# Graph network: banded attention layers, edge messages and count-matrix aggregation layers

A Trainium2 kernel in raw Bass, and a series of changes to it. Each change is traced through the code, then its result is given.

The kernel first counts edges between tiles of 128 nodes and stores the count matrix in DRAM as fp32 (`c32_d`) and fp16 (`c16_d`). Four attention layers then stream fp32 count blocks through `cring`; the Vector engine forms weights, the tensor engine sums them, and senders are taken in bands of width `BAND` below each head's maximum score, with `normalize` dividing by the denominators in `num[0:r, t, :, D]`. An edge-message stage follows. After the third barrier, four passes multiply node features by the counts: SP loads 25 tiles per pass into five fp16 slots (`cnt`) or two fp32 slots (`cnt32`), as `dense_i` selects. `s_ring` tells `sums` that a tile has landed, and `s_ringf`, which starts at `RING` = 5, tells SP how many tiles have been used.

## The inputs

The reference program's inputs, by name, type and shape:

~~~text
x: float32 [3125, 64]
src: int32 [100000]
dst: int32 [100000]
edge_attr_64: float32 [100000, 64]
L0_gnn_Ws: float32 [4, 64, 256]
L0_gnn_attn_l: float32 [4, 4, 64]
L0_gnn_attn_r: float32 [4, 4, 64]
L0_gnn_gat_bias: float32 [4, 256]
L0_gnn_h_bias: float32 [64]
L1_gnn_msg_W1: float32 [192, 128]
L1_gnn_msg_b1: float32 [128]
L1_gnn_msg_W2: float32 [128, 64]
L1_gnn_msg_b2: float32 [64]
L1_gnn_node_W1: float32 [128, 128]
L1_gnn_node_b1: float32 [128]
L1_gnn_node_W2: float32 [128, 64]
L1_gnn_node_b2: float32 [64]
L1_gnn_ln_scale: float32 [64]
L1_gnn_ln_offset: float32 [64]
L2_gnn_Wl: float32 [3, 64, 64]
L2_gnn_Wr: float32 [3, 64, 64]
L2_gnn_b: float32 [3, 64]
L2_gnn_gamma: float32 [3, 64]
L2_gnn_beta: float32 [3, 64]
L2_gnn_Wp: float32 [64, 192]
L2_gnn_bp: float32 [64]
L3_gnn_W: float32 [64, 64]
L3_gnn_b: float32 [64]
~~~

## The kernel

This version passes the check below. Parts that the changes do not touch are left out, as marked.

~~~python
from contextlib import ExitStack
import numpy as np
import concourse.bass as bass
from concourse import mybir
from concourse.alu_op_type import AluOpType as ALU
f32 = mybir.dt.float32
bf16 = mybir.dt.bfloat16
f16 = mybir.dt.float16
i32 = mybir.dt.int32
ACT = mybir.ActivationFunctionType
AX = mybir.AxisListType
N, E, D = 3125, 100000, 64
P = 128
T = (N + P - 1) // P
NP = T * P
TAIL = N - (T - 1) * P
HEADS, L0, L2, HID = 4, 4, 3, 128
DA = D + 1
BANK = 512
EXACT = 2048
BIG = 1.0e30
CT = 7
NCC = CT * P
NCH = (E + P - 1) // P
FULL = E // P
LASTE = E - FULL * P
PADD = 1 << 15
WN = 8
NW = NP // WN
WPT = P // WN
KEYS = T * WN
RNG = 1024
OHR = 4
GW = [BANK] * (N // BANK) + [N % BANK]
NGR = len(GW)
BAND = 64.0
RC, PB = 7, 2
NBLKS = NGR * T
W_AT, E_AT, TR_AT, SC_AT = (2, 5, 8, 11), (4, 9, 14, 19), 16, 19
NORM_AT, MIN_AT = tuple(a + 3 for a in W_AT), tuple(a + 3 for a in E_AT)
GE = 4 * P
NGE = (NCH + 3) // 4
ZR = 4
RING = 5
PASSES = L2 + 1
def tiles_of(gi):
    return range(4 * gi, min(4 * gi + 4, T))
def build(nc, x_in, src_in, dst_in, attr_in, W0, al0, ar0, gb0, hb0, mW1, mb1, mW2, mb2, nW1, nb1,
          nW2, nb2, lnS, lnO, Wl2, Wr2, b2_, gam2, bet2, Wp2, bp2, W3, b3, out):
    ctx = ExitStack()
    with ctx:
        def sb(name, shape, dt=f32):
            return ctx.enter_context(nc.sbuf_tensor(name, shape, dt))
        def sem(name):
            return ctx.enter_context(nc.semaphore(name))
        def dram(name, shape, dt=f32):
            return nc.dram_tensor(name, shape, dt, kind="Internal").ap()
        c32_d = dram("c32_d", [T, P, NP])
        c16_d = dram("c16_d", [T, P, NP], f16)
        h_d = dram("h_d", [NP, D])
        invd_d = dram("invd_d", [NP])
        ident = sb("ident", [128, 128])
        ones16 = sb("ones16", [128, 2], f16)
        zeros16 = sb("zeros16", [P, BANK], f16)
        nid = sb("nid", [P, T])
        nid_i = sb("nid_i", [P, T], i32)
        dense_i = sb("dense_i", [1, 1], i32)
        dmax = sb("dmax", [P, 2])
        rng_f = sb("rng_f", [1, NW + 1])
        rng_g = sb("rng_g", [1, NW])
        rng = sb("rng", [1, NW], i32)
        mr_f = sb("mr_f", [1, 2, NGE], i32)
        mr_s = sb("mr_s", [1, 2, NGE], i32)
        mr_t = sb("mr_t", [1, NGE])
        mrng = sb("mrng", [1, NGE], i32)
        nb_i = sb("nb_i", [1, L0], i32)
        dT = sb("dT", [P, NCC])
        sT = sb("sT", [P, NCC], i32)
        deg = sb("deg", [P, T])
        odeg = sb("odeg", [P, T])
        dinv = sb("dinv", [P, T])
        invd = sb("invd", [P, T])
        x = sb("x", [P, T, D])
        h = sb("h", [P, T, D])
        stat = sb("stat", [P, T])
        std = sb("std", [P, T])
        rstd = sb("rstd", [P, T])
        W1b = sb("W1b", [D, HID])
        W1ca = sb("W1ca", [2 * D, HID])
        W2s = sb("W2s", [HID, D])
        b1c = sb("b1c", [HID, 1])
        b2b = sb("b2b", [P, D])
        nW1s = sb("nW1s", [128, HID])
        nW2s = sb("nW2s", [HID, D])
        nb1c = sb("nb1c", [HID, 1])
        nb2b = sb("nb2b", [P, D])
# ... lines 97 to 104 left out
        WX = sb("WX", [DA, L0, HEADS, DA])
        WL = sb("WL", [D, L0 + 1, 2 * HEADS])
# ... lines 107 to 109 left out
        AW = 37900
        arena = sb("arena", [128, AW])
        at = {}
        def share(part, parts, shape, dt=f32):
            n = int(np.prod(shape))
            words = n if dt in (f32, i32) else (n + 1) // 2
            lo = at.get(part, 0)
            at[part] = lo + words
            assert at[part] <= AW, (part, at[part])
            v = arena[0:parts, lo:lo + words]
            v = v if dt == f32 else v.bitcast(dt)[:, 0:n]
            names = ["a", "b", "c", "d"][:len(shape)]
            if len(shape) > 1:
                v = v.rearrange(f"p ({' '.join(names)}) -> p {' '.join(names)}", **dict(zip(names, shape)))
            return v
# ... lines 125 to 128 left out
        KT = share("build", P, [RNG])
# ... lines 130 to 143 left out
        G = share("gat", P, [T, HEADS, DA])
        num = share("gat", P, [T, HEADS, DA])
        Eb = share("gat", P, [2, HEADS, BANK])
        cring = share("gat", P, [RC, BANK])
# ... lines 148 to 171 left out
        nbf = share("gat", 1, [2 * HEADS])
        rec = share("gat", P, [HEADS])
        tmp = share("gat", P, [HEADS, DA])
        lamv = share("gat", P, [HEADS])
# ... lines 176 to 205 left out
        yT = share("late", D, [NP])
        cnt = share("late", P, [RING, NP], f16)
        cnt32 = cnt.rearrange("p r n -> p (r n)").bitcast(f32)[:, 0:2 * NP].rearrange("p (r n) -> p r n", r=2)
        tab = share("late", P, [T, D])
        assert at["late"] <= at["msg"]
        ps = ctx.enter_context(nc.psum_tensor("ps", [128, 8 * BANK], f32))
        def bank(b, parts=128, n=1):
            return ps[0:parts, b * BANK:(b + n) * BANK]
# ... lines 214 to 338 left out
        s_parts = sem("feature_parts_made")
        s_ring = [sem(f"counts_tile_landed{i}") for i in range(RING)]
        s_ringf = sem("counts_tile_used")
        s_aggp = sem("sums_in_psum")
        s_aggT = sem("layer_sums_copied")
# ... lines 344 to 349 left out
        s_xd = sem("layer_added_to_x")
        s_gate = sem("gates_passed_late")
        s_out = sem("output_ready")
        s_outst = sem("output_stored")
        def take(eng, sem_, n):
            eng.wait_ge(sem_, n).then_inc(sem_, -n)
        def wait_reg(eng, sem_, value, gate):
            eng.wait_ge(sem_, value).then_inc(gate, 1)
        def barrier(eng, k):
            eng.drain().then_inc(s_bar, 1)
            eng.wait_ge(s_bar, 5 * k)
        def is_dense(eng):
            return eng.value_load(dense_i[0:1, 0:1], min_val=0, max_val=1)
        def window(eng, w):
            both = eng.value_load(rng[0:1, bass.ds(w, 1)], min_val=1, max_val=NCC * RNG + NCC)
            return eng.snap(both // RNG), eng.snap(both % RNG)
        def edge_tiles(eng, g):
            both = eng.value_load(mrng[0:1, bass.ds(g, 1)], min_val=0, max_val=24 * 64 + 24)
            return eng.snap(both // 64), eng.snap(both % 64)
        def bands(eng, layer):
            return eng.value_load(nb_i[0:1, bass.ds(layer, 1)], min_val=1, max_val=1 << 20)
        def w_of(gi):
            return GW[gi]
        def rows_of(t):
            return TAIL if t == T - 1 else P
        block = ctx.enter_context(nc.Block())
        @block.sync
        def _(eng):
# ... lines 378 to 412 left out
                eng.dma_start(bpb[:, :], bp2.unsqueeze(0).to_broadcast([P, D])).then_inc(s_w2, 16)
                eng.dma_start(b3b[:, :], b3.unsqueeze(0).to_broadcast([P, D])).then_inc(s_w2, 16)
            def store_tile(t, b):
                take(eng, b_cA[b], 1)
                eng.dma_start(c32_d[:, :, bass.ds(t * P, P)].rearrange("b a d -> a b d"), c32s[:, b]).then_inc(b_st32[b], 16)
                take(eng, b_16b[b], 1)
                eng.dma_start(c16_d[:, :, bass.ds(t * P, P)].rearrange("b a d -> a b d"), c16s[:, b]).then_inc(b_st16[b], 16)
            with nc.allow_non_contiguous_dma("runs of a tile's receivers"):
                with eng.Fori(0, T // 2) as t2:
                    for b in range(2):
                        store_tile(t2 * 2 + b, b)
                for t in range(T // 2 * 2, T):
                    store_tile(t, t % 2)
            for b in range(2):
                eng.wait_ge(b_st32[b], 16)
                eng.wait_ge(b_st16[b], 16)
            barrier(eng, 1)
            def load_counts():
                for gi in range(NGR):
                    for t in range(T):
                        i = gi * T + t
                        eng.wait_ge(g_cfree, i + 1)
                        eng.dma_start(cring[:, i % RC, 0:w_of(gi)], c32_d[t, :, gi * BANK:gi * BANK + w_of(gi)])\
                           .then_inc(g_cl[i % RC], 16)
                take(eng, g_cfree, NBLKS)
            with eng.Fori(0, L0) as layer:
                load_counts()
                take(eng, g_nb["SP"], 1)
                count = bands(eng, layer)
                with eng.If(count > 1):
                    with eng.Fori(1, count):
                        load_counts()
            barrier(eng, 2)
            with nc.allow_non_contiguous_dma("rows of nodes"):
                eng.wait_ge(s_h, 2)
                eng.dma_start(h_d.rearrange("(t p) d -> p t d", p=P), h[:, :, :]).then_inc(m_hst, 16)
                eng.wait_ge(s_invd, 1)
                eng.dma_start(invd_d.rearrange("(t p) -> p t", p=P), invd[:, :]).then_inc(s_invst, 16)
                eng.wait_ge(s_invst, 16)
                eng.dma_start(invd_b, invd_d.unsqueeze(0).to_broadcast([128, NP])).then_inc(s_invb, 16)
                for g in range(NGE):
                    b = g % ZR
                    if g >= ZR:
                        eng.wait_ge(m_zfs, g - ZR + 1)
                        eng.wait_ge(m_dbf, g - ZR + 1)
                    lo, n = g * GE, min(E - g * GE, GE)
                    eng.dma_start(dstb[:, b, 0:n], dst_in[lo:lo + n].unsqueeze(0).to_broadcast([P, n])).then_inc(m_db[b], 16)
                    eng.dma_start(zin[:, b, 0:n // P, 0:D], attr_in[lo:lo + n // P * P, :].rearrange("(k p) d -> p k d", p=P))\
                       .then_inc(m_at[b], 16)
                    if n % P:
                        eng.dma_start(zin[0:n % P, b, n // P, 0:D], attr_in[lo + n // P * P:lo + n, :]).then_inc(m_at[b], 16)
            barrier(eng, 3)
            with eng.If(is_dense(eng) == 1):
                with eng.Fori(0, PASSES) as layer:
                    for t in range(T):
                        wait_reg(eng, s_ringf, layer * T + (t + 1), s_gate)
                        eng.dma_start(cnt[:, t % RING, :], c16_d[t, :, :]).then_inc(s_ring[t % RING], 16)
            with eng.If(is_dense(eng) == 0):
                with eng.Fori(0, PASSES) as layer:
                    for t in range(T):
                        wait_reg(eng, s_ringf, layer * T + (t + RING - 1), s_gate)
                        eng.dma_start(cnt32[:, t % 2, :], c32_d[t, :, :]).then_inc(s_ring[t % 2], 16)
            eng.wait_ge(s_out, 1)
            with nc.allow_non_contiguous_dma("rows of nodes"):
                eng.dma_start(out[0:(T - 1) * P, :].rearrange("(t p) d -> p t d", p=P), x[:, 0:T - 1, :]).then_inc(s_outst, 16)
            eng.dma_start(out[(T - 1) * P:N, :], x[0:TAIL, T - 1, :]).then_inc(s_outst, 16)
            eng.wait_ge(s_outst, 32)
        @block.gpsimd
        def _(eng):
            eng.memset(ds_i[:, 0, CT - 1, :], PADD)
            eng.memset(ds_i[:, 1, CT - 1, :], 0)
            eng.memset(x[:, T - 1, :], 0.0)
            eng.drain().then_inc(s_epad, 1)
            eng.memset(ident[:, :], 0.0)
            eng.memset(ones16[:, :], 1.0)
            eng.memset(zeros16[:, :], 0.0)
            eng.iota(iota_wi[:, :], pattern=[[WN, NW + 1]], base=0, channel_multiplier=0)
            eng.iota(nid_i[:, :], pattern=[[P, T]], base=0, channel_multiplier=1)
            eng.drain()
            eng.affine_select(out=ident[:, :], in_=ident[:, :], compare_op=ALU.not_equal, fill=1.0,
                              base=0, pattern=[[-1, 128]], channel_multiplier=1)
            eng.tensor_copy(iota_w[:, :], iota_wi[:, :])
            eng.tensor_copy(nid[:, :], nid_i[:, :])
            eng.drain()
            eng.iota(iota_wi[:, 0:NW], pattern=[[BANK, NW]], base=0, channel_multiplier=0)
            eng.drain()
            eng.tensor_copy(wofs[:, :], iota_wi[:, 0:NW])
            eng.drain()
            eng.iota(iota_wi[:, 0:KEYS], pattern=[[1, KEYS]], base=0, channel_multiplier=0)
            eng.drain()
            eng.tensor_copy(iota_k[:, :], iota_wi[:, 0:KEYS])
            eng.tensor_copy(iota_h[:, :], iota_wi[:, 0:P])
            eng.drain().then_inc(s_const, 1)
            eng.wait_ge(s_rng, 1)
            eng.memset(osum, 0.0)
            eng.drain()
            eng.sem_inc(b_st16[0], 16)
            eng.sem_inc(b_st16[1], 16)
            eng.sem_inc(b_deg[0], 1)
            eng.sem_inc(b_deg[1], 1)
            def cast_tile(b):
                take(eng, b_cB[b], 1)
                take(eng, b_st16[b], 16)
                take(eng, b_deg[b], 1)
                eng.tensor_copy(c16s[:, b], c32s[:, b]).then_inc(b_16a[b], 1)
                eng.tensor_tensor(osum, osum, c32s[:, b], ALU.add)
                eng.drain().then_inc(b_16b[b], 1)
                eng.sem_inc(b_pool[b], 1)
            with eng.Fori(0, T // 2):
                for b in range(2):
                    cast_tile(b)
            for t in range(T // 2 * 2, T):
                cast_tile(t % 2)
            eng.wait_ge(s_bad, 1)
            eng.partition_all_reduce(dmax[:, 1:2], dmax[:, 0:1], P, bass.bass_isa.ReduceOp.max)
            eng.drain().then_inc(s_dmax, 1)
            barrier(eng, 1)
            def stationary_rows(rows):
                take(eng, g_gq, 1)
                for c in range(1, T // 5):
                    j = slice(5 * c, 5 * c + 5)
                    eng.tensor_tensor(G[:, j, :, 0:D], rows[:, j, :].unsqueeze(2).to_broadcast([P, 5, HEADS, D]),
                                      gm[:, j, :].unsqueeze(3).to_broadcast([P, 5, HEADS, D]), ALU.mult).then_inc(g_g, 1)
# ... lines 536 to 551 left out
            for g in range(NGE):
# ... lines 553 to 555 left out
                for k in range(4):
                    eng.indirect_dma_start(out=zin[:, b, k, D:2 * D], out_offset=None, in_=h_d,
                                           in_offset=bass.IndirectOffsetOnAxis(ap=sT[:, 4 * g + k:4 * g + k + 1], axis=0))\
                       .then_inc(m_ld[b], 16)
            barrier(eng, 3)
        @block.scalar
        def _(eng):
            def deviations(k):
                eng.wait_ge(s_var, k)
                eng.activation(std[:, :], stat[:, :], ACT.Sqrt).then_inc(s_std, 1)
# ... lines 566 to 569 left out
            def window_pair(t16, b, wp):
                take(eng, b_win[wp % 2], 1)
                eng.activation(c32s[:, b, :, wp * 2 * WN:(wp + 1) * 2 * WN].rearrange("p b (k d) -> p k b d", k=2),
                               win_ps[wp % 2].rearrange("p (k b d) -> p k b d", k=2, b=T), ACT.Copy)\
                   .then_inc(b_wfree[wp % 2], 1)
            def evict_tile(b):
                take(eng, b_st32[b], 16)
                take(eng, b_pool[b], 1)
                for wp in range(WPT // 2):
                    window_pair(None, b, wp)
                eng.drain().then_inc(b_cA[b], 1)
                eng.sem_inc(b_cB[b], 1)
# ... lines 582 to 591 left out
            def keep_transpose(gi):
                w = len(tiles_of(gi)) * P
                eng.activation(hTn[:, gi * BANK:gi * BANK + w], tr_ps[0:D, 0:w], ACT.Copy).then_inc(g_htn, 1)
            def start_layer(layer):
                eng.activation(hT, hTn, ACT.Copy)
                for hh in range(HEADS):
                    eng.activation(WRr[:, hh, :],
                                   WL[:, bass.ds(layer, 1), HEADS + hh:HEADS + hh + 1].rearrange("p o c -> p (o c)")
                                   .to_broadcast([D, P]), ACT.Copy)
                eng.drain().then_inc(g_hT, 1)
            def rectify(gi, hh):
                eng.wait_ge(g_ec, gi * HEADS + hh + 1)
                eng.activation(Eb[:, gi % 2, hh, 0:w_of(gi)], Eb[:, gi % 2, hh, 0:w_of(gi)], ACT.Exp, scale=0.8).then_inc(g_eb, 1)
            def keep_sums(gi):
                for hh in range(HEADS):
                    eng.wait_ge(g_acc, 2 * gi + (2 if hh == 3 else 1))
                    eng.activation(accS[:, hh, 0:w_of(gi)], acc_ps[hh][0:DA, 0:w_of(gi)], ACT.Copy).then_inc(g_af, 1)
            def keep_tile(t, first):
                r = rows_of(t)
                eng.wait_ge(g_hn, t + 1)
                kept = num[0:r, t] if first else tmp[0:r]
                eng.activation(kept, hn_ps[0:r].rearrange("p (h d) -> p h d", h=HEADS), ACT.Copy).then_inc(g_num, 1)
                if not first:
                    take(eng, g_df, 1)
                    eng.activation(ff, df, ACT.Exp).then_inc(g_ff, 1)
# ... lines 617 to 664 left out
            def keep_edges(q):
                take(eng, m_zt, 1)
                eng.activation(zT[:, q, :], zt_ps[q], ACT.Copy).then_inc(m_zT, 1)
            def edge_group(u, last):
                if not last:
                    keep_edges((u + 1) % 2)
                take(eng, m_hid, 1)
                eng.activation(hidT[:, u % 2, :], hid_ps[u % 2], ACT.Relu, bias=b1c[:, 0:1]).then_inc(m_hT, 1)
# ... lines 673 to 703 left out
        def _(eng):
# ... lines 705 to 727 left out
                        def visit(c, start):
                            take(eng, b_made, 1)
                            slot = eng.snap((c + w) % OHR)
                            eng.matmul(to, hi1h[:, bass.ds(slot, 1), :].rearrange("p o c -> p (o c)"),
                                       key1h[:, bass.ds(slot, 1), :].rearrange("p o c -> p (o c)"), start=start, stop=True,
                                       skip_group_check=True).then_inc(b_free, 1)
# ... lines 734 to 738 left out
            def degrees(t, b):
                take(eng, b_16a[b], 1)
                for i in range(T):
                    last = eng.matmul(deg_ps[:, t:t + 1] if isinstance(t, int) else deg_ps[:, bass.ds(t, 1)],
                                      c16s[:, b, i, :], ones16[:, 0:1], start=(i == 0), stop=(i == T - 1),
                                      skip_group_check=True)
                last.then_inc(b_deg[b], 1)
# ... lines 746 to 755 left out
            def transpose_new(gi):
                for j, t in enumerate(tiles_of(gi)):
                    last = eng.transpose(tr_ps[0:D, j * P:(j + 1) * P], hnew[:, t, :], ident[:, :])
                last.then_inc(g_tr, 1)
            def scores(gi, wl):
                eng.wait_ge(g_htn, gi + 1)
                for t in tiles_of(gi):
                    last = eng.matmul(sc_ps[:, t, :], hTn[:, t * P:(t + 1) * P], wl, start=True, stop=True)
                if gi == NGR - 1:
                    last.then_inc(g_sc, 1)
            def spread_receivers(gi, hh, to):
                eng.matmul(to[:, 0:w_of(gi)], WRr[:, hh, :], hT[:, gi * BANK:gi * BANK + w_of(gi)], start=True, stop=True)\
                   .then_inc(g_ep, 1)
# ... lines 769 to 864 left out
            def transpose_edges(it, u):
                q = u % 2
                n = it + 1
                end = isinstance(it, int) and it * ZR + u == NGE - 1
                wait_reg(eng, m_ld[u], n * 64, m_gate)
                wait_reg(eng, m_at[u], n * 16 + (16 if end and LASTE else 0), m_gate)
                for k in range(4):
                    last = eng.transpose(zt_ps[q][:, k * P:(k + 1) * P], zin[:, u, k, :], ident[:, :])
                last.then_inc(m_zt, 1)
# ... lines 874 to 877 left out
                def parts(t, hot, part):
                    return eng.matmul(hid_ps[q], Bp[:, part, bass.ds(t, 1), :].rearrange("p o f -> p (o f)"), ohT[:, hot, :],
                                      start=(part == 0 and hot < 2), stop=False, skip_group_check=True)
# ... lines 881 to 907 left out
            def messages(u):
                q = u % 2
                take(eng, m_hT, 1)
                for k in range(4):
                    last = eng.matmul(msg_ps[:, k * D:(k + 1) * D], hidT[:, q, k * P:(k + 1) * P], W2s[:, :],
                                      start=True, stop=True)
                last.then_inc(m_msg, 1)
            def edge_group(it, u, begin=False, last=False):
                if not last:
                    transpose_edges(it + (1 if u == ZR - 1 else 0), (u + 1) % ZR)
                hidden(it, u)
                if not begin:
                    scatter(it - (1 if u == 0 else 0), (u - 1) % ZR)
                messages(u)
# ... lines 922 to 947 left out
            def transpose_features(k):
                eng.wait_ge(s_h, 2 + k)
                for t in range(T):
                    last = eng.transpose(tiles_ps[0:D, t, :], h[:, t, :], ident[:, :])
                last.then_inc(s_trall, 1)
                eng.wait_ge(s_hTc, k)
            def sums(k):
                wait_reg(eng, s_parts, k + 1, s_gate)
                with eng.If(is_dense(eng) == 1):
                    for g in range(0, N, BANK):
                        w = min(BANK, N - g)
                        eng.matmul(allT_ps[:, g:g + w], hp12[:, 0, :], zeros16[:, 0:w], start=True, stop=False,
                                   skip_group_check=True)
                    with eng.Fori(0, T // RING) as r:
                        for b in range(RING):
                            wait_reg(eng, s_ring[b], (k * (T // RING) + r + 1) * 16, s_gate)
                            for part in (hp12, hp3):
                                lhs = part[:, bass.ds(r * RING + b, 1), :].rearrange("p o c -> p (o c)")
                                for g in range(0, N, BANK):
                                    w = min(BANK, N - g)
                                    last = eng.matmul(allT_ps[:, g:g + w], lhs, cnt[:, b, g:g + w], start=False,
                                                      stop=False, skip_group_check=True)
                            last.then_inc(s_ringf, 1)
                    for g in range(0, N, BANK):
                        w = min(BANK, N - g)
# ... lines 973 to 975 left out
                with eng.If(is_dense(eng) == 0):
                    for t in range(T):
                        n = T // 2 + (T % 2 if t % 2 == 0 else 0)
                        wait_reg(eng, s_ring[t % 2], (k * n + (t // 2 + 1)) * 16, s_gate)
                        for g in range(0, N, BANK):
                            w = min(BANK, N - g)
                            last = eng.matmul(allT_ps[0:D, g:g + w], tab[:, t, :], cnt32[:, t % 2, g:g + w],
                                              start=(t == 0), stop=(t == T - 1))
                        last.then_inc(s_ringf, 1)
                    eng.drain().then_inc(s_aggp, 1)
                wait_reg(eng, s_aggT, k + 1, s_gate)
            transpose_features(1)
            with eng.Fori(0, L2) as layer:
# ... lines 989 to 993 left out
                last.then_inc(s_y, 1)
                wait_reg(eng, s_hTall, layer + 1, s_gate)
                for t in range(T):
                    last = eng.matmul(tiles_ps[:, t, :], hTall[:, t * P:(t + 1) * P], iw[:, :], start=True, stop=True)
                last.then_inc(s_back, 1)
                wait_reg(eng, s_xd, layer + 1, s_gate)
            transpose_features(2)
            for t in range(T):
# ... lines 1002 to 1010 left out
        def _(eng):
            V = nc.vector
            def normed(k, inp, outp, relu, xc, sq):
                V.tensor_reduce(stat[:, :], inp[:, :, :], AX.X, ALU.add)
                V.drain()
                V.tensor_scalar(stat[:, :], stat[:, :], 1.0 / D, None, ALU.mult)
                V.drain()
                V.tensor_tensor(xc, inp[:, :, :], stat[:, :].unsqueeze(2).to_broadcast([P, T, D]), ALU.subtract)
# ... lines 1019 to 1024 left out
                eng.wait_ge(s_std, k)
                V.reciprocal(rstd[:, :], std[:, :])
                V.drain()
                V.tensor_tensor(sq, xc, rstd[:, :].unsqueeze(2).to_broadcast([P, T, D]), ALU.mult)
                V.drain()
                if relu:
                    V.tensor_scalar(outp, sq, 0.0, None, ALU.max)
                else:
                    V.tensor_copy(outp, sq)
                V.drain()
            eng.wait_ge(s_edges, 16 * 6)
            V.tensor_scalar(bits_i[:, 0], ds_i[:, 0], 3, None, ALU.logical_shift_right)
            V.tensor_scalar(bits_i[:, 1], ds_i[:, 0], WN - 1, None, ALU.bitwise_and)
            V.tensor_scalar(bits_i[:, 2], ds_i[:, 1], 7, None, ALU.logical_shift_right)
            V.tensor_scalar(bits_i[:, 3], ds_i[:, 1], P - 1, None, ALU.bitwise_and)
            V.tensor_copy(edge_f[:, 2], ds_i[:, 0])
            V.tensor_copy(edge_f[:, 3], ds_i[:, 1])
# ... lines 1042 to 1048 left out
            for i in range(CT):
                V.tensor_scalar(ind[:, i, :], iota_w, edge_f[:, 2, i, P - 1:P], None, ALU.is_gt)
            V.drain().then_inc(s_ind, 1)
            eng.wait_ge(s_keyp, 1)
# ... lines 1053 to 1071 left out
            V.drain()
            V.scalar_tensor_tensor(rng_g[:, :], rng_f[:, 0:NW], float(RNG), rng_f[:, 1:NW + 1], ALU.mult, ALU.add)
            V.tensor_scalar(mr_s[:, :, :], mr_f[:, :, :], 7, None, ALU.logical_shift_right)
            V.drain()
            V.tensor_scalar(rng[:, :], rng_g[:, :], 1.0, None, ALU.add)
            V.tensor_scalar(mr_t[:, :], mr_s[:, 1, :], float(T - 1), None, ALU.min)
            V.drain()
            V.scalar_tensor_tensor(mrng[:, :], mr_s[:, 0, :], 64.0, mr_t[:, :], ALU.mult, ALU.add)
            V.drain().then_inc(s_rng, 1)
            eng.wait_ge(s_x, 32)
            eng.wait_ge(s_keyc, 4)
            normed(1, x, h[:, :, :], True, c32s[:, 0, :, 0:D], c32s[:, 1, :, 0:D])
            def count_tile(t):
                for k in range(WPT):
                    w = t * WPT + k
                    lo, hi = window(eng, w)
                    with eng.Fori(lo, hi) as c:
                        take(eng, b_free, 1)
                        slot = eng.snap((c + w) % OHR)
                        V.tensor_scalar(hi1h[:, bass.ds(slot, 1), :].rearrange("p o c -> p (o c)"), iota_h,
                                        hiT[:, bass.ds(c, 1)], None, ALU.is_equal)
                        V.tensor_scalar(key1h[:, bass.ds(slot, 1), :].rearrange("p o c -> p (o c)"), iota_k,
                                        wofs[:, bass.ds(w, 1)], KT[:, bass.ds(c, 1)], ALU.add, ALU.is_equal).then_inc(b_made, 1)
            with eng.Fori(0, T) as t:
                count_tile(t)
            eng.wait_ge(s_deg, 1)
            V.tensor_copy(deg[:, :], deg_ps)
            V.drain()
            V.tensor_reduce(dmax[:, 0:1], deg[:, :], AX.X, ALU.max)
            V.drain().then_inc(s_bad, 1)
            eng.wait_ge(s_dmax, 1)
            V.tensor_reduce(odeg[:, :], osum, AX.X, ALU.add)
            V.tensor_scalar(dense_i[0:1, 0:1], dmax[0:1, 1:2], float(EXACT), None, ALU.is_le)
            barrier(eng, 1)
            V.tensor_copy(hnew, h[:, :, :])
            V.drain().then_inc(s_h, 1)
            V.sem_inc(g_pfree, PB)
            V.sem_inc(g_cfree, RC)
            def normalize(t, first):
                r = rows_of(t)
                if not first:
                    eng.wait_ge(g_num, t + 1)
                    V.tensor_scalar(lamv[0:r], tmp[0:r, :, D], 0.0, 2 * BIG, ALU.is_gt, ALU.mult)
                    V.drain()
                    V.scalar_tensor_tensor(lamv[0:r], lamv[0:r], -BIG, lam[0:r, t, :], ALU.add, ALU.min)
                    V.drain()
                    V.tensor_tensor(mnew[0:r], Mx[0:r, t, :], lamv[0:r], ALU.max)
                    V.drain()
                    V.tensor_tensor(df[0:r, 0, :], Mx[0:r, t, :], mnew[0:r], ALU.subtract)
                    V.tensor_tensor(df[0:r, 1, :], lamv[0:r], mnew[0:r], ALU.subtract)
                    V.drain().then_inc(g_df, 1)
                    V.tensor_copy(Mx[0:r, t, :], mnew[0:r])
                    eng.wait_ge(g_ff, t + 1)
                    V.tensor_tensor(tmp[0:r], tmp[0:r], ff[0:r, 1, :].unsqueeze(2).to_broadcast([r, HEADS, DA]), ALU.mult)
                    V.tensor_tensor(num[0:r, t], num[0:r, t], ff[0:r, 0, :].unsqueeze(2).to_broadcast([r, HEADS, DA]), ALU.mult)
                    V.drain()
                    V.tensor_tensor(num[0:r, t], num[0:r, t], tmp[0:r], ALU.add)
                    V.drain()
                else:
                    eng.wait_ge(g_num, t + 1)
                V.reciprocal(rec[0:r], num[0:r, t, :, D])
                V.drain()
                V.tensor_tensor(tmp[0:r, :, 0:D], num[0:r, t, :, 0:D], rec[0:r].unsqueeze(2).to_broadcast([r, HEADS, D]),
                                ALU.mult)
                V.drain()
                V.tensor_reduce(hnew[0:r, t, :], tmp[0:r, :, 0:D].rearrange("p h d -> p d h"), AX.X, ALU.add)\
                 .then_inc(g_new, 1)
            def clamp_receivers(gi, hh, frm):
                w = w_of(gi)
                eng.wait_ge(g_ep, gi * HEADS + hh + 1)
                V.tensor_scalar(Eb[:, gi % 2, hh, 0:w], frm[:, 0:w], mbj[:, hh:hh + 1], BAND, ALU.add, ALU.min)\
                 .then_inc(g_ec, 1)
            def layer_pass(first):
                rows = hnew if first else h[:, :, :]
                V.tensor_scalar(a1, a0, boff[:, 0:1], None, ALU.add)
                V.tensor_scalar(mbj, mb[:, 0:HEADS], boff[:, 0:1], None, ALU.subtract)
                V.drain()
                V.tensor_scalar(ac, a1, -BAND, 0.0, ALU.max, ALU.min)
                V.drain().then_inc(g_a, 1)
                V.tensor_scalar(mk, a1, -BAND, None, ALU.is_gt)
                V.tensor_tensor(tt_, sc[:, :, HEADS:2 * HEADS], mbj.unsqueeze(1).to_broadcast([P, T, HEADS]), ALU.add)
                V.drain()
                V.scalar_tensor_tensor(mk, a1, 0.0, mk, ALU.is_le, ALU.mult)
                V.tensor_scalar(uu_, tt_, -BAND, 0.0, ALU.add, ALU.max)
                V.tensor_scalar(tt_, tt_, 0.2, None, ALU.mult)
                V.drain()
                V.scalar_tensor_tensor(lam, uu_, 0.8, tt_, ALU.mult, ALU.add)
                take(eng, g_x, 1)
                V.tensor_tensor(gm, ge, mk, ALU.mult)
                V.drain().then_inc(g_gq, 1)
                V.tensor_copy(G[:, :, :, D], gm)
                V.tensor_tensor(G[:, 0:5, :, 0:D], rows[:, 0:5, :].unsqueeze(2).to_broadcast([P, 5, HEADS, D]),
                                gm[:, 0:5, :].unsqueeze(3).to_broadcast([P, 5, HEADS, D]), ALU.mult).then_inc(g_g0, 1)
                for hh in range(HEADS):
                    clamp_receivers(0, hh, acc_ps[hh])
                for gi in range(NGR):
                    w = w_of(gi)
                    for t in range(T):
                        i = gi * T + t
                        cs = cring[:, i % RC, 0:w]
                        eng.wait_ge(g_cl[i % RC], 16 * (i // RC + 1))
                        if t // 4 == gi:
                            j = t % 4 * P
                            V.tensor_tensor(cs[:, j:min(j + P, w)], cs[:, j:min(j + P, w)], ident[:, 0:min(P, w - j)], ALU.add)
                            V.drain()
                        for hh in range(HEADS):
                            slot = (i % PB) * HEADS + hh
                            if t == 0:
                                eng.wait_ge(g_eb, gi * HEADS + hh + 1)
                            if hh == 0:
                                eng.wait_ge(g_pfree, i + 1)
                            V.scalar_tensor_tensor(prod[:, slot, 0:w], Eb[:, gi % 2, hh, 0:w], qe[:, t, hh:hh + 1], cs,
                                                   ALU.max, ALU.mult).then_inc(g_pr, 1)
                        if gi < NGR - 1 and t in MIN_AT:
                            clamp_receivers(gi + 1, MIN_AT.index(t), e_ps)
                        if gi and t in NORM_AT:
                            if first and gi == 1 and t == NORM_AT[0]:
                                eng.wait_ge(g_pc, 1)
                            normalize(tiles_of(gi - 1)[NORM_AT.index(t)], first)
                normalize(T - 1, first)
                if first:
                    V.tensor_scalar(Mx, num[:, :, :, D], 0.0, 2 * BIG, ALU.is_gt, ALU.mult)
                    V.drain()
                    V.scalar_tensor_tensor(Mx, Mx, -BIG, lam, ALU.add, ALU.min)
                    take(eng, g_pc, 1)
                else:
# ... lines 1198 to 1202 left out
                V.drain()
            V.memset(num, 0.0)
            with eng.Fori(0, L0) as layer:
                take(eng, g_sc, 1)
                V.tensor_copy(sc, sc_ps)
                V.memset(boff, 0.0)
                V.drain()
                V.tensor_reduce(m8[:, 0:HEADS], sc[:, :, 0:HEADS].rearrange("p t h -> p h t"), AX.X, ALU.max)
                V.tensor_reduce(m8[:, HEADS:2 * HEADS], sc[:, :, 0:HEADS].rearrange("p t h -> p h t"), AX.X, ALU.min)
                V.drain()
                V.tensor_scalar(m8[:, HEADS:2 * HEADS], m8[:, HEADS:2 * HEADS], -1.0, None, ALU.mult)
                V.drain().then_inc(g_m8, 1)
                take(eng, g_m8t, 1)
                V.tensor_reduce(m8r, m8_ps, AX.X, ALU.max)
                V.drain()
                V.tensor_copy(m8b, m8r.to_broadcast([2 * HEADS, P]))
# ... lines 1219 to 1224 left out
                V.drain()
                V.tensor_scalar(a0, a0, 0.0, None, ALU.min)
                V.tensor_reduce(nbf[:, HEADS:HEADS + 1], nbf[:, 0:HEADS], AX.X, ALU.max)
                V.drain()
                V.tensor_scalar(nb_i[:, bass.ds(layer, 1)], nbf[:, HEADS:HEADS + 1], 1.0 / BAND, 1.0, ALU.mult, ALU.add)
                V.drain().then_inc(g_nb["PE"], 1)
                for k in ("SP", "ACT", "POOL"):
# ... lines 1232 to 1234 left out
                with eng.If(count > 1):
                    with eng.Fori(1, count):
                        take(eng, g_sc, 1)
                        V.tensor_scalar(boff, boff, BAND, None, ALU.add)
                        V.drain()
                        layer_pass(False)
# ... lines 1241 to 1247 left out
            V.memset(cat[:, :, D:2 * D], 0.0)
            V.tensor_scalar(stat[:, :], deg[:, :], 1.0, None, ALU.max)
            V.drain()
            V.reciprocal(invd[:, :], stat[:, :])
            V.drain().then_inc(s_invd, 1)
            for gi in range(NGR):
# ... lines 1254 to 1268 left out
            def receivers(it, u):
                tlo, thi = edge_tiles(eng, it * ZR + u)
                wait_reg(eng, m_db[u], (it + 1) * 16, m_gate)
                take(eng, m_ohTf, 1)
                V.tensor_scalar(ohT[:, u % 2, :], dstb[:, u, :], nid[:, bass.ds(tlo, 1)], None, ALU.is_equal).then_inc(m_ohT, 1)
                with eng.If(thi > tlo):
                    with eng.Fori(tlo + 1, thi + 1) as tx:
                        t = eng.snap(tx % T)
                        take(eng, m_xf, 1)
                        V.tensor_scalar(ohT[:, 2, :], dstb[:, u, :], nid[:, bass.ds(t, 1)], None, ALU.is_equal).then_inc(m_xr, 1)
            def one_hots(c, t, b):
                for k in range(4):
                    last = V.tensor_scalar(oh[:, b, k, :], iota_p, tofs[:, bass.ds(t, 1)], dT[:, bass.ds(c + k, 1)],
                                           ALU.add, ALU.is_equal)
                return last
            def add_tile(t, frm):
                V.tensor_tensor(cat[:, bass.ds(t, 1), D:2 * D].rearrange("p o d -> p (o d)"),
                                cat[:, bass.ds(t, 1), D:2 * D].rearrange("p o d -> p (o d)"), frm, ALU.add)
                V.drain()
            def add_group(it, u):
                tlo, _ = edge_tiles(eng, it * ZR + u)
                take(eng, m_sc, 1)
                add_tile(tlo, sct_ps[u % 2])
            def edge_group(it, u, begin=False, last=False):
# ... lines 1293 to 1304 left out
                V.drain()
                V.tensor_scalar(msgs[:, q], msgs[:, q], 0.0, None, ALU.max).then_inc(m_ms, 1)
                with eng.If(thi > tlo):
                    with eng.Fori(tlo + 1, thi + 1) as tx:
# ... lines 1309 to 1336 left out
            barrier(eng, 3)
            V.sem_inc(s_ringf, RING)
            normed(4, x, h[:, :, :], True, xc, sq)
            V.memset(aggT, 0.0)
# ... lines 1341 to 1364 left out
            with eng.Fori(0, L2) as layer:
# ... lines 1366 to 1374 left out
                V.drain()
                V.tensor_scalar(bnst[:, 0:1], bnst[:, 0:1], 1.0 / N, None, ALU.mult)
                V.drain()
                V.tensor_scalar(yT[:, 0:N], yT[:, 0:N], bnst[:, 0:1], None, ALU.subtract)
                V.drain()
                V.tensor_tensor_reduce(out=aggT[0:D, :], in0=yT[:, 0:N], in1=yT[:, 0:N], scale=1.0, scalar=0.0,
# ... lines 1381 to 1383 left out
                eng.wait_ge(s_bns, layer + 1)
                V.reciprocal(bnst[:, 7:8], bnst[:, 2:3])
                V.drain()
                V.tensor_tensor(bnst[:, 5:6], bnst[:, 7:8], bnc[:, 1, bass.ds(layer, 1)], ALU.mult)
# ... lines 1388 to 1397 left out
            V.tensor_tensor(y, tiles64_ps, b3b[:, :].unsqueeze(1).to_broadcast([P, T, D]), ALU.add).then_inc(s_xd, 1)
            V.tensor_scalar(stat[:, :], odeg[:, :], 1.0, None, ALU.add).then_inc(s_var, 1)
            eng.wait_ge(s_std, 6)
            V.reciprocal(dinv[:, :], std[:, :])
            V.drain()
            V.tensor_tensor(tab, y, dinv[:, :].unsqueeze(2).to_broadcast([P, T, D]), ALU.mult)
            V.tensor_scalar(stat[:, :], deg[:, :], 1.0, None, ALU.add)
            V.drain()
            V.reciprocal(rstd[:, :], stat[:, :])
            V.drain()
            V.tensor_tensor(rstd[:, :], rstd[:, :], dinv[:, :], ALU.mult)
# ... lines 1409 to 1416 left out
_INS = ['x', 'src', 'dst', 'edge_attr_64', 'L0_gnn_Ws', 'L0_gnn_attn_l', 'L0_gnn_attn_r', 'L0_gnn_gat_bias',
# ... lines 1418 to 1420 left out
def kernel(**inputs):
# ... lines 1422 to 1425 left out
    for name in _INS:
        a = np.ascontiguousarray(inputs[name])
        arrays[f"in_{name}_dram"] = a
        args.append(nc.dram_tensor(f"in_{name}_dram", a.shape, mybir.dt.from_np(a.dtype), kind="ExternalInput").ap())
    args.append(nc.dram_tensor("out_0_dram", [N, D], f32, kind="ExternalOutput").ap())
# ... lines 1431 to 1434 left out
~~~

## The check

Each version is built for the chip and then run in the instruction-level simulator with its race detector on. The run must end, and the outputs must be finite and agree with the reference within bounds. A version can fail by a data race (a PSUM bank conflict among them), a semaphore race, a deadlock, NaN or inf, wrong values, a read of memory that it has not written, or a refusal by the build. The simulator fills memory that was never written with NaN and refuses most reads of bytes that still belong to an earlier tile.

## Change 1, to the kernel above

This one passes the check and is taken as given; a later change starts from it.

~~~diff
--- before.py
+++ after.py
@@ -33,7 +33,7 @@
 OHR = 4
 GW = [BANK] * (N // BANK) + [N % BANK]
 NGR = len(GW)
-BAND = 64.0
+BAND = 1.0
 RC, PB = 7, 2
 NBLKS = NGR * T
 W_AT, E_AT, TR_AT, SC_AT = (2, 5, 8, 11), (4, 9, 14, 19), 16, 19
@@ -470,7 +470,7 @@
             with eng.If(is_dense(eng) == 0):
                 with eng.Fori(0, PASSES) as layer:
                     for t in range(T):
-                        wait_reg(eng, s_ringf, layer * T + (t + RING - 1), s_gate)
+                        wait_reg(eng, s_ringf, layer * T + (max(t - 1, 0) + RING), s_gate)
                         eng.dma_start(cnt32[:, t % 2, :], c32_d[t, :, :]).then_inc(s_ring[t % 2], 16)
             eng.wait_ge(s_out, 1)
             with nc.allow_non_contiguous_dma("rows of nodes"):
@@ -1129,7 +1129,9 @@
                     V.drain()
                 else:
                     eng.wait_ge(g_num, t + 1)
-                V.reciprocal(rec[0:r], num[0:r, t, :, D])
+                V.tensor_scalar(rec[0:r], num[0:r, t, :, D], 1.0 / BIG, None, ALU.max)
+                V.drain()
+                V.reciprocal(rec[0:r], rec[0:r])
                 V.drain()
                 V.tensor_tensor(tmp[0:r, :, 0:D], num[0:r, t, :, 0:D], rec[0:r].unsqueeze(2).to_broadcast([r, HEADS, D]),
                                 ALU.mult)
~~~

## Change 2, to the kernel above

~~~diff
--- before.py
+++ after.py
@@ -17,7 +17,7 @@
 HEADS, L0, L2, HID = 4, 4, 3, 128
 DA = D + 1
 BANK = 512
-EXACT = 2048
+EXACT = 2
 BIG = 1.0e30
 CT = 7
 NCC = CT * P
@@ -470,7 +470,7 @@
             with eng.If(is_dense(eng) == 0):
                 with eng.Fori(0, PASSES) as layer:
                     for t in range(T):
-                        wait_reg(eng, s_ringf, layer * T + (t + RING - 1), s_gate)
+                        wait_reg(eng, s_ringf, layer * T + (max(t - 1, 0) + RING), s_gate)
                         eng.dma_start(cnt32[:, t % 2, :], c32_d[t, :, :]).then_inc(s_ring[t % 2], 16)
             eng.wait_ge(s_out, 1)
             with nc.allow_non_contiguous_dma("rows of nodes"):
~~~

The change lowers `EXACT` to 2, which selects the `cnt32` branch for degrees above 2, and makes that branch's loads wait for `max(t - 1, 0) + RING` within each pass. Two things are to be checked: whether a pass's first load waits for the previous pass's last read of `cnt32[:, 0, :]`, and whether every `s_ringf` threshold is reached by increments that do not depend on the waiting load.

100,000 edges over 3125 receivers give some receiver at least 32, above 2, so `dense_i` is 0 and the `cnt32` loads run. `T` is 25: even tiles use slot 0, so tile 24 ends a pass there and tile 0 begins the next there. `s_ringf` starts at 5. At t = 0 the threshold is 25·layer + 5, which is all 25·layer earlier tiles, tile 24 included. Its increment sits on the last of seven matmuls, and the Trainium skill's page "TensorE: Matmul & The Clock Gate" says matmuls complete in program order. That tile had also waited on `s_ring[0]`, so its load has landed. t = 1 has the same threshold, and t ≥ 2 asks for t − 1 tiles of the pass, so tile t − 2 is done.

At layer 0, t = 0 and t = 1 need 5, which `V.sem_inc(s_ringf, RING)` supplies alone. Every other wait needs only tiles whose loads SP issued earlier. The largest threshold is 75 + 28 = 103, with 105 posted in all. `sums` expects 13 loads per pass in slot 0 and 12 in slot 1, which is what SP issues.

Verdict: it passes the check.

Result: the version passed the check.

## Change 3, on top of change 1

~~~diff
--- before.py
+++ after.py
@@ -33,7 +33,7 @@
 OHR = 4
 GW = [BANK] * (N // BANK) + [N % BANK]
 NGR = len(GW)
-BAND = 1.0
+BAND = 64.0
 RC, PB = 7, 2
 NBLKS = NGR * T
 W_AT, E_AT, TR_AT, SC_AT = (2, 5, 8, 11), (4, 9, 14, 19), 16, 19
@@ -470,7 +470,7 @@
             with eng.If(is_dense(eng) == 0):
                 with eng.Fori(0, PASSES) as layer:
                     for t in range(T):
-                        wait_reg(eng, s_ringf, layer * T + (max(t - 1, 0) + RING), s_gate)
+                        wait_reg(eng, s_ringf, layer * T + (t + RING - 1), s_gate)
                         eng.dma_start(cnt32[:, t % 2, :], c32_d[t, :, :]).then_inc(s_ring[t % 2], 16)
             eng.wait_ge(s_out, 1)
             with nc.allow_non_contiguous_dma("rows of nodes"):
~~~

The change returns `BAND` to 64.0 and the `cnt32` load threshold to `t + RING - 1`, and keeps the floor of `1.0 / BIG` under the denominator in `normalize`. Two things are to be checked: whether every final denominator in `num[0:r, t, :, D]` lies above that floor, and whether the `is_dense(eng) == 0` loads, if they execute, never overwrite a `cnt32` slot still being read.

`mk` keeps senders with `a1` above −64 and not above 0. `lam` is 0.2·`tt_` plus 0.8·max(`tt_` − 64, 0), the log scale by which `normalize` merges bands, so a kept sender weighs exp(leaky(`tt_` + `a1`) − `lam`). Up to `tt_` = 64 the exponent is at least 0.2·`a1`, above −12.8; beyond it, it is `a1` + 51.2, again above −12.8. Adding `ident` to `cs` makes each node its own sender. In a merge, where an empty band counts as −`BIG`, the band with the larger `lam` keeps factor 1. A denominator with a sender is therefore above 2.7e-6, and `max` with 1e-30 returns it unchanged; one still without a sender would give 0 times 1e30, which is 0. Drains order the write of `rec`, the in-place reciprocal and its reader.

At t = 0 the `cnt32` threshold is 25·layer + 4, one tile short of covering tile 24 in slot 0, so these loads would be unsafe if executed. The diff alters nothing that feeds `deg`, `dmax` or `dense_i`. The kernel above, stated to pass, has the same `EXACT` of 2048 and this same threshold, which would race there too. The check's graph, with mean degree 32, therefore sets `dense_i` to 1, and the branch is not entered.

Verdict: it passes the check.

Result: the version passed the check.

## Change 4, on top of change 3

~~~diff
--- before.py
+++ after.py
@@ -470,7 +470,7 @@
             with eng.If(is_dense(eng) == 0):
                 with eng.Fori(0, PASSES) as layer:
                     for t in range(T):
-                        wait_reg(eng, s_ringf, layer * T + (t + RING - 1), s_gate)
+                        wait_reg(eng, s_ringf, layer * T + (max(t - 1, 0) + RING), s_gate)
                         eng.dma_start(cnt32[:, t % 2, :], c32_d[t, :, :]).then_inc(s_ring[t % 2], 16)
             eng.wait_ge(s_out, 1)
             with nc.allow_non_contiguous_dma("rows of nodes"):
~~~

The change alters only the `s_ringf` threshold before each `cnt32` load, from `t + RING - 1` to `max(t - 1, 0) + RING` within a pass. Two things are to be checked: whether `V.sem_inc(s_ringf, RING)` and the increments in `sums` reach each threshold without needing the load that waits on it, and whether each `cnt32` slot has been read by its last matmul before it is reloaded.

`V.sem_inc(s_ringf, RING)` posts 5 and `sums` posts 1 per tile, 25 per pass. The new threshold is 25·layer + 5 for t = 0 and t = 1, and 25·layer + t + 4 for t ≥ 2. In the first pass the first two loads need only the 5 already posted. In later passes they need the 25·layer tiles of earlier passes, whose loads SP issued before. Load t ≥ 2 needs tiles up to t − 2, whose loads also precede it in SP's program. The largest value asked is 75 + 28 = 103 of 105 posted, and no load waits on itself.

Only t = 0 differs from the version it starts from, by one more tile. `T` is 25, so slot 0 holds tile 24 at a pass's end, and 25·layer finished tiles include it. Slot 1's last tile, 23, is covered likewise at t = 1. Within a pass, t − 1 finished tiles include tile t − 2, the slot's previous user. The increment is on the tile's last matmul, and matmuls complete in program order. The line stands under `is_dense(eng) == 0`, so the `cnt` loads keep their own threshold.

Verdict: it passes the check.

Result: the version passed the check.

## Change 5, to the kernel above

~~~diff
--- before.py
+++ after.py
@@ -33,7 +33,7 @@
 OHR = 4
 GW = [BANK] * (N // BANK) + [N % BANK]
 NGR = len(GW)
-BAND = 64.0
+BAND = 1.0
 RC, PB = 7, 2
 NBLKS = NGR * T
 W_AT, E_AT, TR_AT, SC_AT = (2, 5, 8, 11), (4, 9, 14, 19), 16, 19
~~~

The change narrows `BAND` from 64.0 to 1.0, so the attention scores are split into narrower bands and `layer_pass(False)` may run more often. Two things are to be checked: whether `num[0:r, t, :, D]` is nonzero at `V.reciprocal`, or any non-finite value there stays out of all that is later used, and whether the semaphores of a band pass are rearmed before the next.

`mk` is 1 only for `a1` above −`BAND` and not above 0. In a layer's first pass `boff` is 0, so only senders within 1.0 of a head's maximum are kept. `gm` is `ge` times `mk`; it fills the denominator column `G[:, :, :, D]` and multiplies the feature columns. A receiver has on average 32 senders and itself out of 3125 nodes, so, once a head's scores spread over several units, a slice of width 1.0 under the maximum leaves receivers with no kept sender. The `ident` term adds the node itself, which may also lie below the slice. For such a receiver and head, denominator and numerators are sums of exact zeros.

`V.reciprocal(rec[0:r], num[0:r, t, :, D])` then gives infinity, and the multiply into `tmp[0:r, :, 0:D]` forms 0 times infinity, which is NaN. `normalize` does this for each tile of the first pass, before a second band can add a sender. `num` stays finite and a later band rewrites `tmp` and `hnew`, so this NaN is transient, but NaN or inf can fail the check all the same.

The rearming of semaphores matters only after that point; the first pass already breaks.

Verdict: it produces NaN or inf.

Result: the version produced NaN or inf.

~~~text
NonfiniteError: arena has 17920 nonfinite elements, 54.6875%
~~~
